# Compressed interaction network over embeddings with a top MLP

A Trainium2 kernel in raw Bass, and a series of changes to it. Each change is traced through the code, then its result is given.

The kernel walks 32 blocks of 16 samples: GpSimd gathers embedding rows into `rows`, they are written to `scratch`, and sync loads them back in the replicated layouts `e_near`, `e_far` and `e_rep`. The vector engine forms products `x`, the scalar engine rounds them to `xh`, the vector engine subtracts to get `xl`, and the tensor engine accumulates three products per tile into PSUM. The weights of layers 1 and 2 are split the same way through three staging rooms, in the order of `PREP`, while block 0 runs. The scalar engine turns PSUM sums into `h` for the next layer and into column sums in `z`, which a small tower reads at the end. Explicit semaphores order the engines and the DMAs; each counts completed steps, and waits name the count that frees a slot or fills it.

## The inputs

The reference program's inputs, by name, type and shape:

~~~text
dense_ctx: float32 [512, 16]
ids: int32 [512, 40]
tbl_0: float32 [125000, 32]
tbl_1: float32 [1250, 32]
tbl_2: float32 [12500, 32]
tbl_3: float32 [1000, 32]
tbl_4: float32 [1250, 32]
tbl_5: float32 [1000, 32]
tbl_6: float32 [1000, 32]
tbl_7: float32 [1000, 32]
tbl_8: float32 [1250, 32]
tbl_9: float32 [125000, 32]
tbl_10: float32 [1250, 32]
tbl_11: float32 [1250, 32]
tbl_12: float32 [1000, 32]
tbl_13: float32 [1250, 32]
tbl_14: float32 [125000, 32]
tbl_15: float32 [12500, 32]
tbl_16: float32 [125000, 32]
tbl_17: float32 [125000, 32]
tbl_18: float32 [1250, 32]
tbl_19: float32 [1000, 32]
tbl_20: float32 [1250, 32]
tbl_21: float32 [12500, 32]
tbl_22: float32 [12500, 32]
tbl_23: float32 [12500, 32]
tbl_24: float32 [1250, 32]
tbl_25: float32 [1250, 32]
tbl_26: float32 [1000, 32]
tbl_27: float32 [12500, 32]
tbl_28: float32 [1000, 32]
tbl_29: float32 [1250, 32]
tbl_30: float32 [125000, 32]
tbl_31: float32 [125000, 32]
tbl_32: float32 [1250, 32]
tbl_33: float32 [1000, 32]
tbl_34: float32 [1250, 32]
tbl_35: float32 [1250, 32]
tbl_36: float32 [1250, 32]
tbl_37: float32 [1000, 32]
tbl_38: float32 [1250, 32]
tbl_39: float32 [1250, 32]
W_top1: float32 [416, 512]
b_top1: float32 [512]
W_top2: float32 [512, 256]
b_top2: float32 [256]
W_top3: float32 [256, 1]
L0_rec_W0: float32 [200, 1600]
L0_rec_b0: float32 [200]
L0_rec_W1: float32 [200, 4000]
L0_rec_b1: float32 [200]
L0_rec_W2: float32 [200, 4000]
L0_rec_b2: float32 [200]
~~~

## The kernel

This version passes the check below.

~~~python
from contextlib import ExitStack
import numpy as np
import concourse.bass as bass
from concourse import mybir
F32 = mybir.dt.float32
F32R = mybir.dt.float32r
I32 = mybir.dt.int32
ALU = mybir.AluOpType
ACT = mybir.ActivationFunctionType
P = 128
BATCH, FIELDS, DIM, DENSE = 512, 40, 32, 16
BLOCK_B = 16
COLS = BLOCK_B * DIM
BLOCKS = BATCH // BLOCK_B
HALF = 100
MAPS = 2 * HALF
DIST = 3
K0 = DIST * FIELDS
TILES0 = 7
K0_LAST = 2 * FIELDS + FIELDS // 2
PAIRS0 = (TILES0 + 1) // 2
WRAP = FIELDS // 2
ROWS_E = FIELDS + WRAP
GH, GM = 25, 5
K1 = GH * GM
HG, MG = HALF // GH, FIELDS // GM
SPREAD = [(0, 16), (16, GH - 16)]
TILES1 = HG * MG
PAIRS1 = TILES1 // 2
MP = MG // 2
PAIRS = PAIRS0 + 2 * PAIRS1
LEAD = PAIRS0 + PAIRS1
XBUF = 3
SBUFS = 3
assert PAIRS % XBUF == 0 and PAIRS % SBUFS == 0
GF = P // BLOCK_B
GATHERS = FIELDS // GF
WRITES = GATHERS + (WRAP + GF - 1) // GF
CHUNK = 4
CHUNKS = TILES1 // CHUNK
AHEAD = 3
PREP = [(1, _c) for _c in range(AHEAD)]
for _k in range(CHUNKS):
    PREP.append((2, _k))
    if _k + AHEAD < CHUNKS:
        PREP.append((1, _k + AHEAD))
STAGED = 3
ZC = 4
ZROWS = HALF + DENSE // ZC
EARLY = BATCH - BLOCK_B
H1T, H2T = 4, 2
TOP_LOADS = 6
def g1_bank(m):
    return (6, 7, 0, 1)[m]
def g2_bank(m):
    return (6, 7)[m]
OUT_BANK = 0
def build_tower(nc, ids, base, table, w0a, w0b, w1, w2, bias, wt1, bt1, wt2, bt2, wt3, dense, out, scratch):
    with ExitStack() as ctx:
        def sb(name, shape, dt=F32):
            return ctx.enter_context(nc.sbuf_tensor(name, shape, dt))
        def sem(name):
            return ctx.enter_context(nc.semaphore(name))
        wh = [sb("wh0", [P, TILES0, MAPS], F32R), sb("wh1", [P, TILES1, MAPS], F32R), sb("wh2", [P, TILES1, MAPS], F32R)]
        wl = [sb("wl0", [P, TILES0, MAPS], F32R), sb("wl1", [P, TILES1, MAPS], F32R), sb("wl2", [P, TILES1, MAPS], F32R)]
        x = sb("x", [P, XBUF, 2, COLS])
        xh = sb("xh", [P, SBUFS, 2, COLS], F32R)
        xl = sb("xl", [P, SBUFS, 2, COLS], F32R)
        e_rep = sb("e_rep", [P, MG, COLS])
        e_near = sb("e_near", [P, 1, COLS])
        e_far = sb("e_far", [P, TILES0, COLS])
        h_rep = [sb("h_rep1", [P, HG, COLS]), sb("h_rep2", [P, HG, COLS])]
        h = sb("h", [P, COLS])
        z = sb("z", [P, 4, BATCH])
        bias_sb = sb("bias_sb", [HALF, 6])
        ids_sb = sb("ids_sb", [P, BLOCKS * GATHERS], I32)
        base_sb = sb("base_sb", [P, GATHERS], I32)
        idx = sb("idx", [P, GATHERS], I32)
        rows = sb("rows", [P, GATHERS, DIM])
        bt1_sb = sb("bt1_sb", [P, H1T])
        bt2_sb = sb("bt2_sb", [P, H2T])
        wt3_sb = sb("wt3_sb", [P, H2T])
        ps = ctx.enter_context(nc.psum_tensor("ps", [P, 8, COLS], F32))
        w0a_st = h_rep[0][:, :, :].rearrange("p a n -> p (a n)")[:, 0:TILES0 * MAPS].rearrange("p (t o) -> p t o", o=MAPS)
        w0b_st = h_rep[1][:, :, :].rearrange("p a n -> p (a n)")[:, 0:TILES0 * MAPS].rearrange("p (t o) -> p t o", o=MAPS)
        w_st = [room.rearrange("p a n -> p (a n)")[:, 0:CHUNK * MAPS].rearrange("p (t o) -> p t o", o=MAPS)
                for room in (h_rep[1][:, 0:2, :], h_rep[1][:, 2:4, :], z[:, 2:4, :])]
        far = e_far[:, :, :].rearrange("p t n -> p (t n)")
        wt1_sb = far[0:ZROWS, 0:2048].rearrange("p (c n) -> p c n", c=ZC)
        wt2_sb = far[:, 2048:3072].rearrange("p (k n) -> p k n", k=H1T)
        g1 = [h_rep[0][:, m, :] for m in range(H1T)]
        g2 = [far[:, 3072:3584], e_near[:, 0, :]]
        y_sb = h[0:1, :]
        ids_loaded = sem("ids_loaded")
        idx_ready = sem("idx_ready")
        gathered = sem("gathered")
        gathered0 = [sem(f"gathered0_{c}") for c in range(GATHERS)]
        scratch_written = sem("scratch_written")
        scratch0_written = sem("scratch0_written")
        w0_loaded = sem("w0_loaded")
        w0_summed = sem("w0_summed")
        w_loaded = [sem(f"w_loaded{b}") for b in range(STAGED)]
        w_high = sem("w_high")
        w_low = sem("w_low")
        w2_low = sem("w2_low")
        bias_loaded = sem("bias_loaded")
        e0_loaded = [sem(f"e0_loaded{q}") for q in range(PAIRS0)]
        e_loaded = [sem(f"e_loaded{p}") for p in range(MP)]
        h_made = [sem("h_made1"), sem("h_made2")]
        h_loaded = [[sem(f"h_loaded{l}_{g}") for g in range(HG)] for l in (1, 2)]
        x_ready = sem("x_ready")
        xh_ready = sem("xh_ready")
        xl_ready = sem("xl_ready")
        x_used = sem("x_used")
        y_read = sem("y_read")
        top_loaded = sem("top_loaded")
        g1_sum = sem("g1_sum")
        g1_ready = sem("g1_ready")
        g2_sum = sem("g2_sum")
        g2_ready = sem("g2_ready")
        out_sum = sem("out_sum")
        y2_last = sem("y2_last")
        z_last = sem("z_last")
        out_ready = sem("out_ready")
        out_written = sem("out_written")
        def stage_tiles(layer, q):
            if layer == 0:
                return 2 * q, min(2, TILES0 - 2 * q), (K0 if 2 * q + 1 < TILES0 else K0_LAST)
            return 2 * q, 2, K1
        block = ctx.enter_context(nc.Block())
        def w_split(layer, c):
            return (w_low, 2 + c) if layer == 1 else (w2_low, 1 + c)
        def write_rows(eng, b, c, f0, top, written):
            n = min(GF, top - f0)
            eng.dma_start(scratch[bass.ds(b * ROWS_E + f0, n), :].rearrange("f (s d) -> (f s) d", d=DIM),
                          rows[0:n * BLOCK_B, c, :]).then_inc(written, 16)
        @block.gpsimd
        def _(pool):
            pool.wait_ge(ids_loaded, 32)
            target = pool.alloc_register("target")
            def gather(b):
                nc.gpsimd.tensor_tensor(idx[:, :], ids_sb[:, bass.ds(b * GATHERS, GATHERS)], base_sb[:, :],
                                        ALU.add).then_inc(idx_ready, 1)
                pool.reg_mov(target, b + 1)
                pool.wait_ge(ids_loaded, 32)
                pool.wait_ge(idx_ready, target)
                for c in range(GATHERS):
                    landed = gathered0[c] if isinstance(b, int) else gathered
                    pool.indirect_dma_start(rows[:, c, :], None, table,
                                            bass.IndirectOffsetOnAxis(ap=idx[:, c:c + 1], axis=0)).then_inc(landed, 16)
                if not isinstance(b, int):
                    pool.wait_ge(gathered, b * (16 * GATHERS))
                    for c in range(GATHERS):
                        write_rows(pool, b, c, GF * c, FIELDS, scratch_written)
                        if GF * c < WRAP:
                            write_rows(pool, b, c, FIELDS + GF * c, ROWS_E, scratch_written)
                if isinstance(b, int):
                    pool.wait_ge(scratch0_written, 16 * WRITES)
                else:
                    pool.wait_ge(scratch_written, b * (16 * WRITES))
            gather(0)
            for c in range(CHUNKS):
                n = PREP.index((2, c))
                pool.wait_ge(w_high, n + 2)
                nc.gpsimd.tensor_tensor(wl[2][0:K1, c * CHUNK:(c + 1) * CHUNK, :], w_st[n % STAGED][0:K1],
                                        wh[2][0:K1, c * CHUNK:(c + 1) * CHUNK, :].bitcast(F32),
                                        ALU.subtract).then_inc(w2_low, 1)
            with pool.Fori(1, BLOCKS) as b:
                gather(b)
        @block.sync
        def _(sp):
            target = sp.alloc_register("target")
            def after(signal, count):
                if not isinstance(count, int):
                    sp.reg_mov(target, count)
                    count = target
                sp.wait_ge(bias_loaded, 16)
                sp.wait_ge(signal, count)
            def load_e0(b):
                if isinstance(b, int) and b == 0:
                    sp.wait_ge(scratch0_written, 16 * WRITES)
                else:
                    after(scratch_written, b * (16 * WRITES))
                for kk in range(DIST):
                    sp.dma_start(e_near[kk * FIELDS:(kk + 1) * FIELDS, 0, :],
                                 scratch[bass.ds(b * ROWS_E, FIELDS), :]).then_inc(e0_loaded[0], 16)
                for q in range(PAIRS0):
                    t, tiles, _ = stage_tiles(0, q)
                    for kk in range(DIST):
                        first = scratch[bass.ds(b * ROWS_E + (DIST * t + kk), FIELDS), :]
                        sp.dma_start(e_far[kk * FIELDS:(kk + 1) * FIELDS, t:t + tiles, :],
                                     bass.AP(first.tensor, first.offset, [[COLS, FIELDS], [DIST * COLS, tiles], [1, COLS]]))\
                          .then_inc(e0_loaded[q], 16)
            def load_e(b, p):
                for a in range(2):
                    j = 2 * p + a
                    for h0, hn in SPREAD:
                        sp.dma_start(e_rep[GM * h0:GM * (h0 + hn), j, :],
                                     scratch[bass.ds(b * ROWS_E + GM * j, GM), :].unsqueeze(0)
                                     .broadcast_to([hn, GM, COLS])).then_inc(e_loaded[p], 16)
            def load_h(layer, count):
                after(h_made[layer - 1], count)
                for g in range(HG):
                    for h0, hn in SPREAD:
                        sp.dma_start(h_rep[layer - 1][GM * h0:GM * (h0 + hn), g, :],
                                     h[GH * g + h0:GH * g + h0 + hn, :].unsqueeze(1)
                                     .broadcast_to([hn, GM, COLS])).then_inc(h_loaded[layer - 1][g], 16)
            sp.dma_start(w0a_st, w0a).then_inc(w0_loaded, 16)
            sp.dma_start(w0b_st, w0b).then_inc(w0_loaded, 16)
            sp.dma_start(bias_sb[:, :], bias).then_inc(bias_loaded, 16)
            for c in range(GATHERS):
                sp.wait_ge(gathered0[c], 16)
                write_rows(sp, 0, c, GF * c, FIELDS, scratch0_written)
            load_e0(0)
            for p in range(MP):
                load_e(0, p)
            def load_w(n):
                layer, c = PREP[n]
                if n < 2:
                    sp.wait_ge(w0_summed, 1)
                elif n >= STAGED:
                    sp.wait_ge(*w_split(*PREP[n - STAGED]))
                sp.dma_start(w_st[n % STAGED], (w1, w2)[layer - 1][:, c * CHUNK:(c + 1) * CHUNK, :]).then_inc(w_loaded[n % STAGED], 16)
            for n in range(STAGED):
                load_w(n)
            load_h(1, 1)
            for n in range(STAGED, len(PREP)):
                load_w(n)
            sp.wait_ge(x_ready, PAIRS0)
            load_e0(1)
            sp.wait_ge(*w_split(1, CHUNKS - 1))
            sp.wait_ge(*w_split(2, CHUNKS - 1))
            sp.dma_start(z[HALF:ZROWS, :, :], dense.rearrange("(p c) b -> p c b", c=ZC)).then_inc(top_loaded, 16)
            sp.dma_start(bt1_sb[:, :], bt1).then_inc(top_loaded, 16)
            sp.dma_start(bt2_sb[:, :], bt2).then_inc(top_loaded, 16)
            sp.dma_start(wt3_sb[:, :], wt3).then_inc(top_loaded, 16)
            def turn(i, last):
                at = i * PAIRS + LEAD
                after(x_ready, i * PAIRS + PAIRS0)
                load_h(2, i + 1)
                after(x_ready, at + PAIRS0)
                load_h(1, i + 2)
                if not last:
                    load_e0(i + 2)
                else:
                    sp.dma_start(wt1_sb, wt1).then_inc(top_loaded, 16)
                    sp.dma_start(wt2_sb, wt2.rearrange("(k p) n -> p k n", k=H1T)).then_inc(top_loaded, 16)
                for p in range(MP):
                    after(x_ready, at + (PAIRS0 + HG * (p + 1)))
                    load_e(i + 1, p)
            with sp.Fori(0, BLOCKS - 2) as i:
                turn(i, False)
            turn(BLOCKS - 2, True)
            sp.wait_ge(x_ready, PAIRS * (BLOCKS - 1) + PAIRS0)
            load_h(2, BLOCKS)
            sp.wait_ge(out_ready, 2)
            sp.dma_start(out, y_sb).then_inc(out_written, 16)
            sp.wait_ge(out_written, 16)
        @block.vector
        def _(dve):
            def multiply(layer, q, turn, s, b):
                t, tiles, k = stage_tiles(layer, q)
                n = turn * PAIRS + s
                if not isinstance(n, int) or n >= XBUF:
                    dve.wait_ge(xl_ready, n - (XBUF - 1))
                o = x[0:k, s % XBUF, 0:tiles, :]
                if layer == 0:
                    dve.wait_ge(e0_loaded[q], (b + 1) * (16 * DIST * (2 if q == 0 else 1)))
                    near = e_near[0:k, 0:1, :].broadcast_to([k, tiles, COLS])
                    far_ = e_far[0:k, t:t + tiles, :]
                    nc.vector.tensor_tensor(o, near, far_, ALU.mult).then_inc(x_ready, 1)
                    return
                p, g = q // HG, q % HG
                if p == 0:
                    dve.wait_ge(h_loaded[layer - 1][g], (b + 1) * (16 * len(SPREAD)))
                if g == 0 and layer == 1:
                    dve.wait_ge(e_loaded[p], (b + 1) * (2 * 16 * len(SPREAD)))
                nc.vector.tensor_tensor(o, h_rep[layer - 1][0:k, g:g + 1, :].broadcast_to([k, tiles, COLS]),
                                        e_rep[0:k, 2 * p:2 * p + 2, :], ALU.mult).then_inc(x_ready, 1)
            def low_part(layer, q, turn, s):
                t, tiles, k = stage_tiles(layer, q)
                n = turn * PAIRS + s
                dve.wait_ge(xh_ready, n + 1)
                if not isinstance(n, int) or n >= SBUFS:
                    dve.wait_ge(x_used, n - (SBUFS - 1))
                nc.vector.tensor_tensor(xl[0:k, s % SBUFS, 0:tiles, :], x[0:k, s % XBUF, 0:tiles, :],
                                        xh[0:k, s % SBUFS, 0:tiles, :].bitcast(F32), ALU.subtract).then_inc(xl_ready, 1)
            def w_low_part(c):
                if c < 0:
                    src, layer, t, tiles, k = w0a_st, 0, 0, TILES0, K0
                    dve.wait_ge(w_high, 1)
                else:
                    n = PREP.index((1, c))
                    src, layer, t, tiles, k = w_st[n % STAGED], 1, c * CHUNK, CHUNK, K1
                    dve.wait_ge(w_high, n + 2)
                nc.vector.tensor_tensor(wl[layer][0:k, t:t + tiles, :], src[0:k],
                                        wh[layer][0:k, t:t + tiles, :].bitcast(F32), ALU.subtract).then_inc(w_low, 1)
            dve.wait_ge(w0_loaded, 32)
            nc.vector.tensor_tensor(w0a_st[0:K0], w0a_st[0:K0], w0b_st[0:K0], ALU.add).then_inc(w0_summed, 1)
            w_low_part(-1)
            for q in range(PAIRS0):
                multiply(0, q, 0, q, 0)
                if q:
                    low_part(0, q - 1, 0, q - 1)
            low_part(0, PAIRS0 - 1, 0, PAIRS0 - 1)
            for c in range(AHEAD):
                w_low_part(c)
            for q in range(PAIRS1):
                multiply(1, q, 0, PAIRS0 + q, 0)
                if q:
                    low_part(1, q - 1, 0, PAIRS0 + q - 1)
                if q % 2 and q // 2 + AHEAD < CHUNKS:
                    w_low_part(q // 2 + AHEAD)
            ORDER = [(0, q, 1) for q in range(PAIRS0)] + [(2, q, 0) for q in range(PAIRS1)] + [(1, q, 1) for q in range(PAIRS1)]
            with dve.Fori(0, BLOCKS - 1) as i:
                for s, (layer, q, ahead) in enumerate(ORDER):
                    multiply(layer, q, i, LEAD + s, i + ahead)
                    before = ORDER[s - 1]
                    low_part(before[0], before[1], i, LEAD + s - 1)
            low_part(1, PAIRS1 - 1, BLOCKS - 1, LEAD - 1)
            for q in range(PAIRS1):
                multiply(2, q, BLOCKS - 1, LEAD + q, BLOCKS - 1)
                if q:
                    low_part(2, q - 1, BLOCKS - 1, LEAD + q - 1)
            low_part(2, PAIRS1 - 1, BLOCKS - 1, LEAD + PAIRS1 - 1)
            for part in range(2):
                dve.wait_ge(y2_last, part + 1)
                nc.vector.tensor_reduce(z[0:HALF, 2 + part, EARLY:BATCH],
                                        x[0:HALF, part, 0, :].rearrange("p (s d) -> p s d", d=DIM),
                                        mybir.AxisListType.X, ALU.add).then_inc(z_last, 1)
        @block.scalar
        def _(act):
            def high_part(layer, q, turn, s):
                t, tiles, k = stage_tiles(layer, q)
                n = turn * PAIRS + s
                act.wait_ge(x_ready, n + 1)
                if not isinstance(n, int) or n >= SBUFS:
                    act.wait_ge(x_used, n - (SBUFS - 1))
                nc.scalar.activation(xh[0:k, s % SBUFS, 0:tiles, :], x[0:k, s % XBUF, 0:tiles, :],
                                     ACT.Copy).then_inc(xh_ready, 1)
            def w_high_part(n):
                if n == 0:
                    src, layer, t, tiles, k = w0a_st, 0, 0, TILES0, K0
                    act.wait_ge(w0_summed, 1)
                else:
                    layer, c = PREP[n - 1]
                    src, t, tiles, k = w_st[(n - 1) % STAGED], c * CHUNK, CHUNK, K1
                    act.wait_ge(w_loaded[(n - 1) % STAGED], 16 * ((n - 1) // STAGED + 1))
                nc.scalar.activation(wh[layer][0:k, t:t + tiles, :], src[0:k], ACT.Copy).then_inc(w_high, 1)
            def hidden(layer, pairs):
                act.wait_ge(x_used, pairs)
                nc.scalar.activation(h[0:HALF, :], ps[0:HALF, 2 * layer, :], ACT.Relu,
                                     bias=bias_sb[:, 2 * layer:2 * layer + 1]).then_inc(h_made[layer], 1)
            def direct(layer, part, b, s, last=False):
                y = ps[0:HALF, 2 * layer + part, s * DIM:(s + 1) * DIM]
                c = layer if layer < 2 else 2 + part
                ins = nc.scalar.activation(y, y, ACT.Relu, bias=bias_sb[:, 2 * layer + part:2 * layer + part + 1],
                                           accum_out=z[0:HALF, c, bass.ds(b * BLOCK_B + s, 1)])
                if last:
                    ins.then_inc(y_read, 1)
            def directs(layer, parts, b):
                jobs = [(layer, part, b, s) for part in parts for s in range(BLOCK_B)]
                return [(*j, n == len(jobs) - 1) for n, j in enumerate(jobs)]
            act.dma_start(ids_sb[:, :], ids).then_inc(ids_loaded, 16)
            act.dma_start(base_sb[:, :], base).then_inc(ids_loaded, 16)
            w_high_part(0)
            for c in range(GATHERS):
                if GF * c < WRAP:
                    act.wait_ge(gathered0[c], 16)
                    write_rows(act, 0, c, FIELDS + GF * c, ROWS_E, scratch0_written)
            act.wait_ge(bias_loaded, 16)
            for q in range(PAIRS0):
                high_part(0, q, 0, q)
            for n in range(AHEAD):
                w_high_part(n + 1)
            hidden(0, PAIRS0)
            todo = directs(0, [1], 0)
            prepared = AHEAD + 1
            w_high_part(prepared)
            prepared += 1
            for q in range(PAIRS1):
                high_part(1, q, 0, PAIRS0 + q)
                if q % 2:
                    for _ in range(2):
                        if prepared <= len(PREP):
                            w_high_part(prepared)
                            prepared += 1
                direct(*todo.pop(0))
            def turn(i):
                ORDER = [(0, q) for q in range(PAIRS0)] + [(2, q) for q in range(PAIRS1)] + [(1, q) for q in range(PAIRS1)]
                todo = []
                for s, (layer, q) in enumerate(ORDER):
                    high_part(layer, q, i, LEAD + s)
                    if s == SBUFS - 1:
                        hidden(1, i * PAIRS + LEAD)
                        todo += directs(1, [1], i)
                    elif s == PAIRS0 + HG - 1:
                        hidden(0, i * PAIRS + (LEAD + PAIRS0))
                        todo += directs(0, [1], i + 1)
                    elif s == PAIRS0 + PAIRS1 + SBUFS - 1:
                        act.wait_ge(x_used, i * PAIRS + (LEAD + PAIRS0 + PAIRS1))
                        todo += directs(2, [0, 1], i)
                    else:
                        for _ in range(3):
                            if todo:
                                direct(*todo.pop(0))
                while todo:
                    direct(*todo.pop(0))
            with act.Fori(0, BLOCKS - 1) as i:
                turn(i)
            def hidden_top1(n, lo, hi):
                for m in range(H1T):
                    act.wait_ge(g1_sum, n * H1T + m + 1)
                    nc.scalar.activation(g1[m][:, lo:hi], ps[:, g1_bank(m), lo:hi], ACT.Relu,
                                         bias=bt1_sb[:, m:m + 1]).then_inc(g1_ready, 1)
            def hidden_top2(n, lo, hi):
                for m in range(H2T):
                    act.wait_ge(g2_sum, n * H2T + m + 1)
                    nc.scalar.activation(g2[m][:, lo:hi], ps[:, g2_bank(m), lo:hi], ACT.Relu,
                                         bias=bt2_sb[:, m:m + 1]).then_inc(g2_ready, 1)
            def output(n, lo, hi):
                act.wait_ge(out_sum, n + 1)
                nc.scalar.activation(y_sb[:, lo:hi], ps[0:1, OUT_BANK, lo:hi], ACT.Copy).then_inc(out_ready, 1)
            hidden(1, PAIRS * (BLOCKS - 1) + LEAD)
            hidden_top1(0, 0, EARLY)
            hidden_top2(0, 0, EARLY)
            todo = directs(1, [1], BLOCKS - 1)
            for q in range(PAIRS1):
                high_part(2, q, BLOCKS - 1, LEAD + q)
                if q == HG - 1:
                    output(0, 0, EARLY)
                if q >= HG:
                    for _ in range(2):
                        if todo:
                            direct(*todo.pop(0))
            for part in range(2):
                act.wait_ge(x_used, PAIRS * BLOCKS)
                nc.scalar.activation(x[0:HALF, part, 0, :], ps[0:HALF, 4 + part, :], ACT.Relu,
                                     bias=bias_sb[:, 4 + part:5 + part]).then_inc(y2_last, 1)
            hidden_top1(1, EARLY, BATCH)
            hidden_top2(1, EARLY, BATCH)
            output(1, EARLY, BATCH)
        @block.tensor
        def _(pe):
            def contract(layer, q, turn, at):
                n, s = turn * PAIRS + at, at % SBUFS
                t0, tiles, k_ = stage_tiles(layer, q)
                total = TILES0 if layer == 0 else TILES1
                def mm(half, w, xs, a, start, stop):
                    t = t0 + a
                    return nc.tensor.matmul(ps[0:HALF, 2 * layer + half, :], w[layer][0:k_, t, half * HALF:(half + 1) * HALF],
                                            xs[0:k_, s, a, :], start=start, stop=stop)
                pe.wait_ge(xh_ready, n + 1)
                for a in range(tiles):
                    for half in range(2):
                        mm(half, wh, xh, a, t0 + a == 0, False)
                        mm(half, wl, xh, a, False, False)
                pe.wait_ge(xl_ready, n + 1)
                for a in range(tiles):
                    for half in range(2):
                        last = mm(half, wh, xl, a, False, t0 + a == total - 1)
                last.then_inc(x_used, 1)
            pe.wait_ge(w_low, 1)
            for q in range(PAIRS0):
                contract(0, q, 0, q)
            for q in range(PAIRS1):
                if q % 2 == 0:
                    pe.wait_ge(*w_split(1, q // 2))
                contract(1, q, 0, PAIRS0 + q)
            pe.wait_ge(*w_split(2, CHUNKS - 1))
            with pe.Fori(0, BLOCKS - 1) as i:
                pe.wait_ge(y_read, i * 3 + 1)
                for q in range(PAIRS0):
                    contract(0, q, i, LEAD + q)
                for q in range(PAIRS1):
                    contract(2, q, i, LEAD + PAIRS0 + q)
                pe.wait_ge(y_read, i * 3 + 2)
                for q in range(PAIRS1):
                    contract(1, q, i, LEAD + PAIRS0 + PAIRS1 + q)
            def tower(n, lo, hi):
                for m in range(H1T):
                    for c in range(ZC):
                        last = nc.tensor.matmul(ps[:, g1_bank(m), lo:hi], wt1_sb[:, c, m * P:(m + 1) * P],
                                                z[0:ZROWS, c, lo:hi], start=(c == 0), stop=(c == ZC - 1))
                    last.then_inc(g1_sum, 1)
                for m in range(H2T):
                    for k in range(H1T):
                        if m == 0:
                            pe.wait_ge(g1_ready, n * H1T + k + 1)
                        last = nc.tensor.matmul(ps[:, g2_bank(m), lo:hi], wt2_sb[:, k, m * P:(m + 1) * P],
                                                g1[k][:, lo:hi], start=(k == 0), stop=(k == H1T - 1))
                    last.then_inc(g2_sum, 1)
                for k in range(H2T):
                    pe.wait_ge(g2_ready, n * H2T + k + 1)
                    last = nc.tensor.matmul(ps[0:1, OUT_BANK, lo:hi], wt3_sb[:, k:k + 1], g2[k][:, lo:hi],
                                            start=(k == 0), stop=(k == H2T - 1))
                last.then_inc(out_sum, 1)
            pe.wait_ge(top_loaded, 16 * TOP_LOADS)
            pe.wait_ge(y_read, 3 * (BLOCKS - 1) + 1)
            pe.wait_ge(x_ready, PAIRS * (BLOCKS - 1) + LEAD)
            tower(0, 0, EARLY)
            for q in range(PAIRS1):
                contract(2, q, BLOCKS - 1, LEAD + q)
            pe.wait_ge(z_last, 2)
            pe.wait_ge(y_read, 3 * (BLOCKS - 1) + 2)
            tower(1, EARLY, BATCH)
def kernel(**inputs):
    import concourse.bacc as bacc
    from concourse.bass_utils import run_bass_kernel_spmd
    tables = [np.asarray(inputs[f"tbl_{f}"]) for f in range(FIELDS)]
    starts = np.concatenate([[0], np.cumsum([t.shape[0] for t in tables])[:-1]]).astype(np.int32)
    def lane(a, rows=P):
        return np.concatenate([a, np.zeros((rows - a.shape[0], *a.shape[1:]), a.dtype)]) if a.shape[0] < rows else a
    def cin_weights(w):
        w = np.asarray(w).reshape(MAPS, HG, GH, MP, 2, GM)
        return lane(np.ascontiguousarray(w.transpose(2, 5, 3, 1, 4, 0)).reshape(K1, TILES1, MAPS))
    w0 = np.asarray(inputs["L0_rec_W0"]).reshape(MAPS, FIELDS, FIELDS)
    near = np.zeros((DIST, FIELDS, TILES0, MAPS), w0.dtype)
    far = np.zeros((DIST, FIELDS, TILES0, MAPS), w0.dtype)
    for k in range(FIELDS // 2 + 1):
        for hh in range(FIELDS if k < FIELDS // 2 else FIELDS // 2):
            m = (hh + k) % FIELDS
            near[k % DIST, hh, k // DIST] = w0[:, hh, m]
            if k:
                far[k % DIST, hh, k // DIST] = w0[:, m, hh]
    def cols(v, n):
        return np.ascontiguousarray(np.asarray(v).reshape(n, -1).T)
    arrays = {
        "ids": np.ascontiguousarray(np.asarray(inputs["ids"]).reshape(BLOCKS, BLOCK_B, GATHERS, GF).transpose(3, 1, 0, 2)
                                    .reshape(P, BLOCKS * GATHERS)),
        "base": np.ascontiguousarray(np.repeat(starts.reshape(GATHERS, GF).T, BLOCK_B, axis=0)),
        "table": np.concatenate(tables),
        "w0a": lane(near.reshape(K0, TILES0, MAPS)),
        "w0b": lane(far.reshape(K0, TILES0, MAPS)),
        "w1": cin_weights(inputs["L0_rec_W1"]),
        "w2": cin_weights(inputs["L0_rec_W2"]),
        "bias": np.concatenate([cols(inputs[f"L0_rec_b{n}"], 2) for n in range(3)], axis=1),
        "wt1": np.ascontiguousarray(np.concatenate([
            np.asarray(inputs["W_top1"])[:ZC * HALF].reshape(ZC, HALF, -1).transpose(1, 0, 2),
            np.asarray(inputs["W_top1"])[ZC * HALF:].reshape(DENSE // ZC, ZC, -1)])),
        "bt1": cols(inputs["b_top1"], H1T),
        "wt2": np.asarray(inputs["W_top2"]),
        "bt2": cols(inputs["b_top2"], H2T),
        "wt3": cols(inputs["W_top3"], H2T),
        "dense": np.ascontiguousarray(np.asarray(inputs["dense_ctx"]).T),
    }
    nc = bacc.Bacc("TRN2", target_bir_lowering=False, num_devices=1)
    args = {k: nc.dram_tensor(f"in_{k}", a.shape, mybir.dt.from_np(a.dtype), kind="ExternalInput").ap()
            for k, a in arrays.items()}
    args["out"] = nc.dram_tensor("out_y", (1, BATCH), F32, kind="ExternalOutput").ap()
    args["scratch"] = nc.dram_tensor("scratch_e", (BLOCKS * ROWS_E, COLS), F32, kind="Internal").ap()
    build_tower(nc, **args)
    r = run_bass_kernel_spmd(nc, [{f"in_{k}": a for k, a in arrays.items()}], core_ids=[0])
    return r.results[0]["out_y"].reshape(BATCH, 1)
~~~

## The check

Each version is built for the chip and then run in the instruction-level simulator with its race detector on. The run must end, and the outputs must be finite and agree with the reference within bounds. A version can fail by a data race (a PSUM bank conflict among them), a semaphore race, a deadlock, NaN or inf, wrong values, a read of memory that it has not written, or a refusal by the build. The simulator fills memory that was never written with NaN and refuses most reads of bytes that still belong to an earlier tile.

## Change 1, to the kernel above

~~~diff
--- before.py
+++ after.py
@@ -138,17 +138,17 @@
         def _(pool):
             pool.wait_ge(ids_loaded, 32)
             target = pool.alloc_register("target")
-            def gather(b):
+            def gather(b, first=False):
                 nc.gpsimd.tensor_tensor(idx[:, :], ids_sb[:, bass.ds(b * GATHERS, GATHERS)], base_sb[:, :],
                                         ALU.add).then_inc(idx_ready, 1)
                 pool.reg_mov(target, b + 1)
                 pool.wait_ge(ids_loaded, 32)
                 pool.wait_ge(idx_ready, target)
                 for c in range(GATHERS):
-                    landed = gathered0[c] if isinstance(b, int) else gathered
+                    landed = gathered0[c] if first else gathered
                     pool.indirect_dma_start(rows[:, c, :], None, table,
                                             bass.IndirectOffsetOnAxis(ap=idx[:, c:c + 1], axis=0)).then_inc(landed, 16)
-                if not isinstance(b, int):
+                if not first:
                     pool.wait_ge(gathered, b * (16 * GATHERS))
                     for c in range(GATHERS):
                         write_rows(pool, b, c, GF * c, FIELDS, scratch_written)
@@ -158,14 +158,15 @@
                     pool.wait_ge(scratch0_written, 16 * WRITES)
                 else:
                     pool.wait_ge(scratch_written, b * (16 * WRITES))
-            gather(0)
+            gather(0, first=True)
+            gather(1)
             for c in range(CHUNKS):
                 n = PREP.index((2, c))
                 pool.wait_ge(w_high, n + 2)
                 nc.gpsimd.tensor_tensor(wl[2][0:K1, c * CHUNK:(c + 1) * CHUNK, :], w_st[n % STAGED][0:K1],
                                         wh[2][0:K1, c * CHUNK:(c + 1) * CHUNK, :].bitcast(F32),
                                         ALU.subtract).then_inc(w2_low, 1)
-            with pool.Fori(1, BLOCKS) as b:
+            with pool.Fori(2, BLOCKS) as b:
                 gather(b)
         @block.sync
         def _(sp):
@@ -194,10 +195,8 @@
             def load_e(b, p):
                 for a in range(2):
                     j = 2 * p + a
-                    for h0, hn in SPREAD:
-                        sp.dma_start(e_rep[GM * h0:GM * (h0 + hn), j, :],
-                                     scratch[bass.ds(b * ROWS_E + GM * j, GM), :].unsqueeze(0)
-                                     .broadcast_to([hn, GM, COLS])).then_inc(e_loaded[p], 16)
+                    sp.dma_start(e_rep[0:K1, j, :], scratch[bass.ds(b * ROWS_E + GM * j, GM), :].unsqueeze(0)
+                                 .broadcast_to([GH, GM, COLS])).then_inc(e_loaded[p], 16)
             def load_h(layer, count):
                 after(h_made[layer - 1], count)
                 for g in range(HG):
@@ -212,8 +211,6 @@
                 sp.wait_ge(gathered0[c], 16)
                 write_rows(sp, 0, c, GF * c, FIELDS, scratch0_written)
             load_e0(0)
-            for p in range(MP):
-                load_e(0, p)
             def load_w(n):
                 layer, c = PREP[n]
                 if n < 2:
@@ -221,13 +218,17 @@
                 elif n >= STAGED:
                     sp.wait_ge(*w_split(*PREP[n - STAGED]))
                 sp.dma_start(w_st[n % STAGED], (w1, w2)[layer - 1][:, c * CHUNK:(c + 1) * CHUNK, :]).then_inc(w_loaded[n % STAGED], 16)
+            load_e(0, 0)
             for n in range(STAGED):
                 load_w(n)
             load_h(1, 1)
             for n in range(STAGED, len(PREP)):
+                if n % 3 == 1 and n // 3 < MP:
+                    load_e(0, n // 3)
                 load_w(n)
-            sp.wait_ge(x_ready, PAIRS0)
-            load_e0(1)
+                if n == len(PREP) - 3:
+                    sp.wait_ge(x_ready, PAIRS0)
+                    load_e0(1)
             sp.wait_ge(*w_split(1, CHUNKS - 1))
             sp.wait_ge(*w_split(2, CHUNKS - 1))
             sp.dma_start(z[HALF:ZROWS, :, :], dense.rearrange("(p c) b -> p c b", c=ZC)).then_inc(top_loaded, 16)
@@ -274,7 +275,7 @@
                 if p == 0:
                     dve.wait_ge(h_loaded[layer - 1][g], (b + 1) * (16 * len(SPREAD)))
                 if g == 0 and layer == 1:
-                    dve.wait_ge(e_loaded[p], (b + 1) * (2 * 16 * len(SPREAD)))
+                    dve.wait_ge(e_loaded[p], (b + 1) * (2 * 16))
                 nc.vector.tensor_tensor(o, h_rep[layer - 1][0:k, g:g + 1, :].broadcast_to([k, tiles, COLS]),
                                         e_rep[0:k, 2 * p:2 * p + 2, :], ALU.mult).then_inc(x_ready, 1)
             def low_part(layer, q, turn, s):
~~~

The change gathers block 1 before the layer 2 weight split, loads `e_rep` with one broadcast DMA per tile, and interleaves `load_e` and `load_e0(1)` with `load_w`. Two things are to be checked: whether block 1's writes from `rows` to `scratch` finish before `gather(2)` overwrites `rows`, and whether the new sync order leaves no circular wait among `load_w`, `load_e` and the compute engines.

In `gather(1)` `first` is false, so five gathers raise `gathered` to the awaited 80, and eight `write_rows` raise `scratch_written` by 16 each, to 128. The closing branch tests `isinstance(b, int)` and awaits `scratch0_written`, already 128, which says nothing of those eight. The order comes through sync. `load_e0(1)` awaits `scratch_written` 128 and stands before `load_w(15)`; the scalar copy of that load brings `w_high` to 17; the pool's last split awaits 17 before `pool.Fori(2, BLOCKS)`. `rows` is free at `gather(2)`.

`load_e(0, 0)` precedes every `load_w`, and n = 4, 7, 10 issue p = 1, 2, 3; two DMAs each reach the awaited 32. Pair 4 needs `load_w(3)` passed (`w_low` 2), pair 8 `load_w(6)` (`w2_low` 1, from `w_high` 5), pair 12 `load_w(9)` (`w_low` 6, made at q = 3). At each odd q from 3, the first scalar copy's load awaits a pool split fed by earlier copies, and the second's awaits the vector split of q - 2. Every wait points backward, so no circle forms.

Verdict: it passes the check.

Result: the version passed the check.

## Change 2, on top of change 1

~~~diff
--- before.py
+++ after.py
@@ -154,7 +154,7 @@
                         write_rows(pool, b, c, GF * c, FIELDS, scratch_written)
                         if GF * c < WRAP:
                             write_rows(pool, b, c, FIELDS + GF * c, ROWS_E, scratch_written)
-                if isinstance(b, int):
+                if first:
                     pool.wait_ge(scratch0_written, 16 * WRITES)
                 else:
                     pool.wait_ge(scratch_written, b * (16 * WRITES))
@@ -377,8 +377,6 @@
             hidden(0, PAIRS0)
             todo = directs(0, [1], 0)
             prepared = AHEAD + 1
-            w_high_part(prepared)
-            prepared += 1
             for q in range(PAIRS1):
                 high_part(1, q, 0, PAIRS0 + q)
                 if q % 2:
~~~

The change makes the closing wait of `gather` depend on `first`, so `gather(1)` waits on `scratch_written`, and removes the scalar engine's `w_high_part(prepared)` before the layer 1 loop. Two things are to be checked: whether the wait in `gather(1)` covers exactly block 1's writes from `rows`, and whether the loop still issues every remaining `w_high_part` without a circular wait.

Only the pool's `write_rows` raise `scratch_written`; block 0's writes, on sync and scalar, raise `scratch0_written`. `gather(1)` issues five main writes and three for `GF * c < WRAP`, eight in all, so 128. Its closing wait is `b * (16 * WRITES)` = 128, met only when all eight are complete. The Trainium skill's page "DMA: Bandwidth & Descriptors" states that the full 16 of a DMA means its data has landed, so `rows` is free for `gather(2)`.

`prepared` starts at 4, and each odd q takes two copies: 4 and 5 at q = 1, up to 14 and 15 at q = 11, then 16 at q = 13. All of `PREP` is covered. Copies 4 and 5 need `w_low` 2 and 3, made before the loop. At q = 3 the loads need `w_low` 4 and `w2_low` 1, whose split needs `w_high` 5, copy 4. From q = 5 on, the first load awaits the vector split of q - 4 and the second a pool split fed by the first copy of q - 2. The vector split at odd q needs only that q's second copy. Each dependency lies earlier, so the loop drains.

Verdict: it passes the check.

Result: the version passed the check.

## Change 3, on top of change 1

~~~diff
--- before.py
+++ after.py
@@ -154,7 +154,7 @@
                         write_rows(pool, b, c, GF * c, FIELDS, scratch_written)
                         if GF * c < WRAP:
                             write_rows(pool, b, c, FIELDS + GF * c, ROWS_E, scratch_written)
-                if isinstance(b, int):
+                if first:
                     pool.wait_ge(scratch0_written, 16 * WRITES)
                 else:
                     pool.wait_ge(scratch_written, b * (16 * WRITES))
@@ -218,7 +218,6 @@
                 elif n >= STAGED:
                     sp.wait_ge(*w_split(*PREP[n - STAGED]))
                 sp.dma_start(w_st[n % STAGED], (w1, w2)[layer - 1][:, c * CHUNK:(c + 1) * CHUNK, :]).then_inc(w_loaded[n % STAGED], 16)
-            load_e(0, 0)
             for n in range(STAGED):
                 load_w(n)
             load_h(1, 1)
~~~

The change makes the closing wait of `gather` depend on `first`, so `gather(1)` waits on `scratch_written`, and removes the call `load_e(0, 0)` before the first weight loads. Two things are to be checked: whether `gather(1)` waits for block 1's own writes to `scratch`, and whether every `e_loaded[p]` that `multiply` awaits for block 0 is still raised by a load.

`gather(1)` is called without `first`, so it raises `gathered` to 80 and issues eight `write_rows`, which bring `scratch_written` to 128. The closing branch awaits `scratch_written` at `b * (16 * WRITES)` = 128. Block 0's writes count on `scratch0_written`, so the wait covers block 1's own writes.

The block 0 calls of `load_e` that remain stand in `for n in range(STAGED, len(PREP))`. There n = 4, 7, 10 satisfy the test and give p = 1, 2, 3; n = 1, which would give p = 0, lies below the range. `multiply(1, 0, ...)` awaits `e_loaded[0]` at 32 while it stands at 0, so `x_ready` stays at 4.

The scalar engine waits for `x_ready` 5 in its first layer 1 `high_part`, with `w_high` at 5, and the tensor engine then waits for `xh_ready` 5. The pool's second split needs `w_high` 7. Sync stops at `load_w(7)`, which awaits `w_low` 5 from `w_low_part(3)`, behind the vector engine's parked product. The only other load for p = 0 is in `turn`, behind sync's wait. The circle is closed.

Verdict: it deadlocks.

Result: the version deadlocked.

~~~text
DeadlockException: Deadlock detected!
simulate(): machine quiescent with 48 timeline(s) still parked — deadlock:
  core 0 I-105: parked on SemWait { wait: SyncWait { sync_type: semaphore, id: 115, ant_name: Some("w_high"), wait_mode: sem_ge_imm, wait_value: Some(7), wait_reg: None }, receive_overhead_ns: 35 }
  core 0 I-107: parked on DeviceAcquire { device: Engine { engine: Pool, component: WAIT_STAGE }, role: OTHER, parts: DeviceParts { mask: 65535, mode: 0 } }
  core 0 I-109: parked on DeviceAcquire { device: Engine { engine: Pool, component: WAIT_STAGE }, role: OTHER, parts: DeviceParts { mask: 65535, mode: 0 } }
  core 0 I-111: parked on DeviceAcquire { device: Engine { engine: Pool, component: WAIT_STAGE }, role: OTHER, parts: DeviceParts { mask: 65535, mode: 0 } }
[cut]
~~~

## Change 4, on top of change 1

~~~diff
--- before.py
+++ after.py
@@ -145,16 +145,16 @@
                 pool.wait_ge(ids_loaded, 32)
                 pool.wait_ge(idx_ready, target)
                 for c in range(GATHERS):
-                    landed = gathered0[c] if first else gathered
+                    landed = gathered0[c] if isinstance(b, int) else gathered
                     pool.indirect_dma_start(rows[:, c, :], None, table,
                                             bass.IndirectOffsetOnAxis(ap=idx[:, c:c + 1], axis=0)).then_inc(landed, 16)
-                if not first:
+                if not isinstance(b, int):
                     pool.wait_ge(gathered, b * (16 * GATHERS))
                     for c in range(GATHERS):
                         write_rows(pool, b, c, GF * c, FIELDS, scratch_written)
                         if GF * c < WRAP:
                             write_rows(pool, b, c, FIELDS + GF * c, ROWS_E, scratch_written)
-                if isinstance(b, int):
+                if first:
                     pool.wait_ge(scratch0_written, 16 * WRITES)
                 else:
                     pool.wait_ge(scratch_written, b * (16 * WRITES))
~~~

The change selects `gathered0` and skips the pool's `write_rows` whenever `b` is a Python integer, and makes the closing wait depend on `first`. Two things are to be checked: whether block 1's rows are written to `scratch` so that `scratch_written` reaches the awaited count, and whether the counts on `gathered` in the loop match the gathers that raise it.

In `gather(1)` `b` is the Python integer 1, so its five gathers raise `gathered0[c]`, and the branch `if not isinstance(b, int):` with all eight pool `write_rows` is skipped. The writes on sync and scalar carry block 0 and raise `scratch0_written`. `first` is false, so the closing wait is for `scratch_written` at 1 * 128 while it stands at 0. The only instructions that raise it are in `gather(b)` inside `pool.Fori(2, BLOCKS)`, later on the same engine, so the pool waits for itself.

The others follow. The pool's first split never runs, `w2_low` stays 0, and sync's `load_w(6)` awaits 1. The scalar engine stops at `w_high_part(7)`, which needs that load, and the vector engine at `w_low_part(4)`, which needs `w_high` 8.

The loop's counts are a second fault. At b = 2 the wait on `gathered` is 2 * 80 = 160, but only that trip's 80 would have been raised. The pool parks ahead of the loop, so the wait on `scratch_written` is met first.

Verdict: it deadlocks.

Result: the version deadlocked.

~~~text
DeadlockException: Deadlock detected!
simulate(): machine quiescent with 18 timeline(s) still parked — deadlock:
  Core 0: PL waits for an instruction of its own.
  The program has branches, so an instruction said to be still to come may never run.
  Core 0: PL is stuck at I-93 (EventSemaphore, just before kernel.py:166): scratch_written (Sem108) is 0 and must be >= 128. PL I-150 (DMACopy, kernel.py:135) would add 16, but comes 27 instructions after this wait, on the same engine; 7 more instructions would add to it.
  Core 0: ACT is stuck at I-1141 (Activation, 
~~~

## Change 5, on top of change 2

~~~diff
--- before.py
+++ after.py
@@ -38,12 +38,8 @@
 WRITES = GATHERS + (WRAP + GF - 1) // GF
 CHUNK = 4
 CHUNKS = TILES1 // CHUNK
-AHEAD = 3
-PREP = [(1, _c) for _c in range(AHEAD)]
-for _k in range(CHUNKS):
-    PREP.append((2, _k))
-    if _k + AHEAD < CHUNKS:
-        PREP.append((1, _k + AHEAD))
+AHEAD = 6
+PREP = [(1, _c) for _c in range(AHEAD)] + [(2, 0), (2, 1), (1, 6), (2, 2), (2, 3), (1, 7)] + [(2, _c) for _c in range(4, CHUNKS)]
 STAGED = 3
 ZC = 4
 ZROWS = HALF + DENSE // ZC
@@ -84,7 +80,8 @@
         w0a_st = h_rep[0][:, :, :].rearrange("p a n -> p (a n)")[:, 0:TILES0 * MAPS].rearrange("p (t o) -> p t o", o=MAPS)
         w0b_st = h_rep[1][:, :, :].rearrange("p a n -> p (a n)")[:, 0:TILES0 * MAPS].rearrange("p (t o) -> p t o", o=MAPS)
         w_st = [room.rearrange("p a n -> p (a n)")[:, 0:CHUNK * MAPS].rearrange("p (t o) -> p t o", o=MAPS)
-                for room in (h_rep[1][:, 0:2, :], h_rep[1][:, 2:4, :], z[:, 2:4, :])]
+                for room in (h_rep[1][:, 0:2, :], h_rep[1][:, 2:4, :], z[:, 2:4, :],
+                             e_rep[:, 2:4, :], e_rep[:, 4:6, :], e_rep[:, 6:8, :])]
         far = e_far[:, :, :].rearrange("p t n -> p (t n)")
         wt1_sb = far[0:ZROWS, 0:2048].rearrange("p (c n) -> p c n", c=ZC)
         wt2_sb = far[:, 2048:3072].rearrange("p (k n) -> p k n", k=H1T)
@@ -99,7 +96,7 @@
         scratch0_written = sem("scratch0_written")
         w0_loaded = sem("w0_loaded")
         w0_summed = sem("w0_summed")
-        w_loaded = [sem(f"w_loaded{b}") for b in range(STAGED)]
+        w_loaded = [sem(f"w_loaded{b}") for b in range(AHEAD)]
         w_high = sem("w_high")
         w_low = sem("w_low")
         w2_low = sem("w2_low")
@@ -128,6 +125,8 @@
                 return 2 * q, min(2, TILES0 - 2 * q), (K0 if 2 * q + 1 < TILES0 else K0_LAST)
             return 2 * q, 2, K1
         block = ctx.enter_context(nc.Block())
+        def w_room(n):
+            return (n, 1) if n < AHEAD else (n % STAGED, n // STAGED)
         def w_split(layer, c):
             return (w_low, 2 + c) if layer == 1 else (w2_low, 1 + c)
         def write_rows(eng, b, c, f0, top, written):
@@ -163,7 +162,7 @@
             for c in range(CHUNKS):
                 n = PREP.index((2, c))
                 pool.wait_ge(w_high, n + 2)
-                nc.gpsimd.tensor_tensor(wl[2][0:K1, c * CHUNK:(c + 1) * CHUNK, :], w_st[n % STAGED][0:K1],
+                nc.gpsimd.tensor_tensor(wl[2][0:K1, c * CHUNK:(c + 1) * CHUNK, :], w_st[w_room(n)[0]][0:K1],
                                         wh[2][0:K1, c * CHUNK:(c + 1) * CHUNK, :].bitcast(F32),
                                         ALU.subtract).then_inc(w2_low, 1)
             with pool.Fori(2, BLOCKS) as b:
@@ -215,16 +214,18 @@
                 layer, c = PREP[n]
                 if n < 2:
                     sp.wait_ge(w0_summed, 1)
-                elif n >= STAGED:
-                    sp.wait_ge(*w_split(*PREP[n - STAGED]))
-                sp.dma_start(w_st[n % STAGED], (w1, w2)[layer - 1][:, c * CHUNK:(c + 1) * CHUNK, :]).then_inc(w_loaded[n % STAGED], 16)
+                elif n >= AHEAD:
+                    before = n - AHEAD if n < AHEAD + STAGED else n - STAGED
+                    sp.wait_ge(*w_split(*PREP[before]))
+                sp.dma_start(w_st[w_room(n)[0]], (w1, w2)[layer - 1][:, c * CHUNK:(c + 1) * CHUNK, :]).then_inc(w_loaded[w_room(n)[0]], 16)
             load_e(0, 0)
-            for n in range(STAGED):
+            for n in range(AHEAD):
                 load_w(n)
             load_h(1, 1)
-            for n in range(STAGED, len(PREP)):
-                if n % 3 == 1 and n // 3 < MP:
-                    load_e(0, n // 3)
+            for p in range(1, MP):
+                sp.wait_ge(*w_split(1, AHEAD - MP + p))
+                load_e(0, p)
+            for n in range(AHEAD, len(PREP)):
                 load_w(n)
                 if n == len(PREP) - 3:
                     sp.wait_ge(x_ready, PAIRS0)
@@ -292,7 +293,7 @@
                     dve.wait_ge(w_high, 1)
                 else:
                     n = PREP.index((1, c))
-                    src, layer, t, tiles, k = w_st[n % STAGED], 1, c * CHUNK, CHUNK, K1
+                    src, layer, t, tiles, k = w_st[w_room(n)[0]], 1, c * CHUNK, CHUNK, K1
                     dve.wait_ge(w_high, n + 2)
                 nc.vector.tensor_tensor(wl[layer][0:k, t:t + tiles, :], src[0:k],
                                         wh[layer][0:k, t:t + tiles, :].bitcast(F32), ALU.subtract).then_inc(w_low, 1)
@@ -310,8 +311,8 @@
                 multiply(1, q, 0, PAIRS0 + q, 0)
                 if q:
                     low_part(1, q - 1, 0, PAIRS0 + q - 1)
-                if q % 2 and q // 2 + AHEAD < CHUNKS:
-                    w_low_part(q // 2 + AHEAD)
+                if q in (7, 9):
+                    w_low_part(AHEAD + (q - 7) // 2)
             ORDER = [(0, q, 1) for q in range(PAIRS0)] + [(2, q, 0) for q in range(PAIRS1)] + [(1, q, 1) for q in range(PAIRS1)]
             with dve.Fori(0, BLOCKS - 1) as i:
                 for s, (layer, q, ahead) in enumerate(ORDER):
@@ -345,8 +346,8 @@
                     act.wait_ge(w0_summed, 1)
                 else:
                     layer, c = PREP[n - 1]
-                    src, t, tiles, k = w_st[(n - 1) % STAGED], c * CHUNK, CHUNK, K1
-                    act.wait_ge(w_loaded[(n - 1) % STAGED], 16 * ((n - 1) // STAGED + 1))
+                    src, t, tiles, k = w_st[w_room(n - 1)[0]], c * CHUNK, CHUNK, K1
+                    act.wait_ge(w_loaded[w_room(n - 1)[0]], 16 * w_room(n - 1)[1])
                 nc.scalar.activation(wh[layer][0:k, t:t + tiles, :], src[0:k], ACT.Copy).then_inc(w_high, 1)
             def hidden(layer, pairs):
                 act.wait_ge(x_used, pairs)
@@ -379,11 +380,9 @@
             prepared = AHEAD + 1
             for q in range(PAIRS1):
                 high_part(1, q, 0, PAIRS0 + q)
-                if q % 2:
-                    for _ in range(2):
-                        if prepared <= len(PREP):
-                            w_high_part(prepared)
-                            prepared += 1
+                if q and prepared <= len(PREP):
+                    w_high_part(prepared)
+                    prepared += 1
                 direct(*todo.pop(0))
             def turn(i):
                 ORDER = [(0, q) for q in range(PAIRS0)] + [(2, q) for q in range(PAIRS1)] + [(1, q) for q in range(PAIRS1)]
~~~

The change raises `AHEAD` to 6, stages early weight chunks in three slices of `e_rep` as well through `w_room`, and reorders the weight preparation in `PREP`. Two things are to be checked: whether each `e_rep` slice has been fully read as weights before `load_e(0, p)` overwrites it, and whether the waits of `load_w`, `w_high_part` and `w_low_part` form no cycle.

`load_w(3)` to `load_w(5)` stage chunks 3, 4, 5 in `e_rep` tiles 2-3, 4-5, 6-7, and `load_e(0, p)` writes tiles 2p and 2p + 1. Sync first awaits `w_split(1, AHEAD - MP + p)`, that is `w_low` 5, 6, 7. Each count comes from the `w_low_part` that reads that slice, itself issued after the scalar copy of the slice raised `w_high`. Both readers are done before the overwrite.

Copies 1-6 and low parts 0-5 stand before the layer 1 loop and need only loads 0-5, which wait at most for `w0_summed`; `w_low` is then 7. Loads 6-8 await `w_low` 2, 3, 4. Loads 9, 10, 12, 13, 15 await `w2_low` 1 to 5, each split fed by the copy three before the one that the load serves. `load_w(11)`, for copy 12 at scalar q = 6, awaits `w_low` 8 from vector q = 7; that step needs `high_part` of q = 6, issued ahead of copy 12, and copy 9. `load_w(14)`, for copy 15 at q = 9, awaits `w_low` 9 from vector q = 9, which needs copy 12. No cycle exists.

Verdict: it passes the check.

Result: the version passed the check.

## Change 6, on top of change 2

~~~diff
--- before.py
+++ after.py
@@ -145,10 +145,10 @@
                 pool.wait_ge(ids_loaded, 32)
                 pool.wait_ge(idx_ready, target)
                 for c in range(GATHERS):
-                    landed = gathered0[c] if first else gathered
+                    landed = gathered0[c] if isinstance(b, int) else gathered
                     pool.indirect_dma_start(rows[:, c, :], None, table,
                                             bass.IndirectOffsetOnAxis(ap=idx[:, c:c + 1], axis=0)).then_inc(landed, 16)
-                if not first:
+                if not isinstance(b, int):
                     pool.wait_ge(gathered, b * (16 * GATHERS))
                     for c in range(GATHERS):
                         write_rows(pool, b, c, GF * c, FIELDS, scratch_written)
~~~

The change makes `gather` choose `gathered0` and skip the pool's `write_rows` by testing whether `b` is a Python integer, instead of testing `first`. Two things are to be checked: whether the loop's waits on `gathered` count only gathers that raise it, and whether block 1's writes to `scratch` are issued so that the closing wait of `gather(1)` on `scratch_written` can be met.

The loop waits on `gathered` at `b * (16 * GATHERS)`, so its first trip, b = 2, awaits 160. That count supposes 80 from `gather(1)`. There `b` is the Python integer 1, so `landed` is `gathered0[c]` and `gathered` gets nothing; the first trip itself would bring only 80. This place is a fault, but it lies inside `pool.Fori(2, BLOCKS)`.

The same test skips the block `if not isinstance(b, int):` in `gather(1)`, so none of the eight pool `write_rows` for block 1 is issued. Sync and scalar write only block 0, on `scratch0_written`. `first` is false, so the closing wait is `scratch_written` at 128 against 0. Its raisers all stand in the loop, after this wait on the same engine, so the pool waits for itself and meets this fault first.

The pool's weight splits stand after that wait, so `w2_low` stays 0. Sync's `load_w(6)` awaits `w2_low` 1, the scalar engine's `w_high_part(7)` awaits that load, and the vector engine's `w_low_part(4)` awaits `w_high` 8. Every engine that could go on is behind the pool.

Verdict: it deadlocks.

Result: the version deadlocked.

~~~text
DeadlockException: Deadlock detected!
simulate(): machine quiescent with 17 timeline(s) still parked — deadlock:
  Core 0: PL waits for an instruction of its own.
  The program has branches, so an instruction said to be still to come may never run.
  Core 0: PL is stuck at I-93 (EventSemaphore, just before kernel.py:166): scratch_written (Sem108) is 0 and must be >= 128. PL I-150 (DMACopy, kernel.py:135) would add 16, but comes 27 instructions after this wait, on the same engine; 7 more instructions would add to it.
  Core 0: SP is stuck at I-262 (DMACopy, kernel.py:220): w2_low (Sem117) is 0 and must be >= 1. PL I-94 (TensorTensor, kernel.py:166) would add 1, but comes 1 instruction after I-93, where PL is stuck; 7 more i
~~~

## Change 7, on top of change 2

~~~diff
--- before.py
+++ after.py
@@ -377,6 +377,8 @@
             hidden(0, PAIRS0)
             todo = directs(0, [1], 0)
             prepared = AHEAD + 1
+            w_high_part(prepared)
+            prepared += 1
             for q in range(PAIRS1):
                 high_part(1, q, 0, PAIRS0 + q)
                 if q % 2:
~~~

The change adds one `w_high_part(prepared)` call on the scalar engine between `hidden(0, PAIRS0)` and the layer 1 loop. Two things are to be checked: whether the load that this call awaits can complete without later scalar work, and whether the order and count of `w_high` increments still match what `w_low_part` and the pool's weight split wait for.

The added call is `w_high_part(4)`: it copies `PREP[3]` = (2, 0) from slot 0 and awaits `w_loaded[0]` at 32, so it needs `load_w(3)`. On sync that load follows `load_h(1, 1)`, which awaits `h_made[0]` 1, raised by `hidden(0, PAIRS0)` just ahead on the scalar engine. The load itself awaits `w_low` 2 from `w_low_part(0)`, which needs `w_high` 2, the copy `w_high_part(1)`. All of this scalar work is issued earlier.

`prepared` then starts the loop at 5, and q = 1, 3, 5, 7, 9, 11 take copies 5-6 through 15-16, so all of `PREP` is copied once, in order, and copy n brings `w_high` to n + 1. `w_low_part(3)` to `w_low_part(7)` await `w_high` 6, 8, 10, 12, 14, the first copy of the same odd q. The pool's first five splits await 5, 7, 9, 11, 13, and the loads that wait for those splits serve copies at later q. The second copy at q = 3, 5, 7, 9, 11 needs a load that awaits the vector split of q - 2. The counts match and each wait is met by earlier work.

Verdict: it passes the check.

Result: the version passed the check.
